# A change to a kernel

A Trainium2 kernel in Tile. Each change is traced through the code before it is run; then its result is given, and at the end why.

## The inputs

From the reference program:

~~~python
kernel_name = 'mk_conv_preact_d2_conv_nchw512_3b9ad1'
~~~

The reference program's inputs, by name, type and shape:

~~~text
x: float32 [8, 512, 48, 48]
L0_conv_Wq: float32 [512, 512]
L0_conv_bq: float32 [512]
L0_conv_Wkv: float32 [1024, 512]
L0_conv_bkv: float32 [1024]
L1_conv_in_proj_w: float32 [4, 512, 128]
L1_conv_conv_w: float32 [4, 256, 4]
L1_conv_conv_b: float32 [4, 256]
L1_conv_x_proj_w: float32 [4, 40, 256]
L1_conv_dt_proj_w: float32 [4, 256, 8]
L1_conv_dt_proj_b: float32 [4, 256]
L1_conv_A_log: float32 [4, 256, 16]
L1_conv_D: float32 [4, 256]
L1_conv_out_proj_w: float32 [4, 128, 256]
~~~

## The kernel

This version passes the check below. Parts that the changes do not touch are left out, as marked.

~~~python
from contextlib import ExitStack
import numpy as np
import concourse.bass as bass
import concourse.tile as tile
from concourse import mybir
from concourse._compat import with_exitstack
F32 = mybir.dt.float32
AF = mybir.ActivationFunctionType
ALU = mybir.AluOpType
AX = mybir.AxisListType
PSUM = bass.MemoryType.PSUM
DRAM = bass.MemoryType.DRAM
P = 128
T = 128
LC = 384
NG = 2
SLOTS = 8
TAIL = 128
BANKS = 6
DEPTH = 3
LEAD = 11
ALONE = 4
BEFORE, PERIOD, DENSE, FIRST = 62, 16, 11, -110
C_ID, C_MASK, C_GRP, C_ALL, C_TRI, C_SEL, C_END = 0, 128, 256, 384, 512, 640, 642
def constants():
    c = np.zeros((P, C_END), np.float32)
    p = np.arange(P)
    c[:, C_ID : C_ID + P] = p[:, None] == p[None, :]
    c[:, C_MASK : C_MASK + P] = p[:, None] <= p[None, :]
    c[:, C_GRP : C_GRP + P] = np.where(p[:, None] // 16 == p[None, :] // 16, 1.0 / 16.0, 0.0)
    same = p[:, None] % 64 == p[None, :] % 64
    c[:, C_ALL : C_ALL + P] = same
    c[:, C_TRI : C_TRI + P] = same & (p[:, None] // 64 <= p[None, :] // 64)
    for e in range(2):
        c[e * 64 : e * 64 + 64, C_SEL + e] = 1.0
    return c
@with_exitstack
def attention_then_mamba_kernel(
# ... lines 39 to 54 left out
):
    nc = tc.nc
    B, _, L = x.shape
    NS = 16
    NC = L // LC
    assert L % LC == 0 and LC % T == 0
    cpool = ctx.enter_context(tc.tile_pool(name="consts", bufs=1))
    wpool = ctx.enter_context(tc.tile_pool(name="weights", bufs=1))
    apool = ctx.enter_context(tc.tile_pool(name="attention", bufs=1))
    mpool = ctx.enter_context(tc.tile_pool(name="mamba", bufs=2))
    small = ctx.enter_context(tc.tile_pool(name="small", bufs=2))
    dpool = ctx.enter_context(tc.tile_pool(name="scratch", bufs=4, space=DRAM))
    ps1 = ctx.enter_context(tc.tile_pool(name="ps1", bufs=1, space=PSUM))
    psx = ctx.enter_context(tc.tile_pool(name="psx", bufs=1, space=PSUM))
    psy = ctx.enter_context(tc.tile_pool(name="psy", bufs=1, space=PSUM))
    cst = cpool.tile([P, C_END], F32, name="cst")
# ... lines 71 to 75 left out
    k_tri = cst[:, C_TRI : C_TRI + P]
    hsel = cst[:, C_SEL : C_SEL + 2]
    pair_sum = k_all[:, 0:64]
    wq_sb = cpool.tile([P, 4, 1536], F32, name="wq_sb")
    bqkv_sb = cpool.tile([P, 12], F32, name="bqkv_sb")
    nc.sync.dma_start(out=bqkv_sb, in_=bqkv)
    def load_projections(o):
        src = wqkv.rearrange("(t p) c -> p t c", p=P)
        for j in range(3):
            cols = slice(j * 512 + o * P, j * 512 + (o + 1) * P)
            nc.sync.dma_start(out=wq_sb[:, :, cols], in_=src[:, :, cols])
    power = cpool.tile([P, 4], F32, name="power")
    nc.gpsimd.memset(power, -0.5)
    dbcs = [cpool.tile([64, LC], F32, name=f"dbc_{i}") for i in range(2)]
    for t in dbcs:
        nc.gpsimd.memset(t[32:64, :], 1.0)
    drs = [cpool.tile([P, 2, 1 + LC], F32, name=f"dr_{i}") for i in range(2)]
    for t in drs:
        nc.gpsimd.memset(t[:, :, 0:1], 0.0)
    spare = [ps1.tile([P, 512], F32, name=f"bank{i}") for i in range(BANKS)]
    class Banks:
        def __init__(self):
            self.held = []
        def __call__(self):
            self.held.append(spare.pop(0))
            return self.held[-1]
        def free(self, n=1):
            for _ in range(n):
                spare.append(self.held.pop(0))
    stores, half_no = [], [0]
    def save(out, in_):
        stores.append((half_no[0], out, in_))
    def flush(every=True):
        while stores and (every or stores[0][0] <= half_no[0] - 2):
            _, o, i = stores.pop(0)
            nc.sync.dma_start(out=o, in_=i)
    def group_norm(stats, n, name, bufs):
        bank = Banks()
        yield "1", 1
        mv = small.tile([P, n, 2], F32, tag=f"mv{n}", name=f"mv_{name}", bufs=1)
        for ct in range(n):
            nc.vector.bn_aggr(mv[:, ct, :], stats[:, ct].rearrange("p c s -> p (c s)"))
        mean_ps = bank()
        nc.tensor.matmul(mean_ps[:, 0:n], grp, mv[:, :, 0], start=True, stop=True)
        yield "1", 0
        gm = small.tile([P, 3, n], F32, tag=f"gm{n}", name=f"gm_{name}", bufs=1)
        nc.vector.tensor_copy(gm[:, 0, :], mean_ps[:, 0:n])
        bank.free()
        nc.vector.tensor_sub(gm[:, 1, :], mv[:, :, 0], gm[:, 0, :])
        nc.vector.tensor_mul(gm[:, 2, :], gm[:, 1, :], gm[:, 1, :])
        nc.vector.tensor_add(gm[:, 2, :], gm[:, 2, :], mv[:, :, 1])
        yield "0", 1
        var_ps = bank()
        nc.tensor.matmul(var_ps[:, 0:n], grp, gm[:, 2, :], start=True, stop=True)
        yield "1", 0
        nc.vector.tensor_scalar_add(gm[:, 2, :], var_ps[:, 0:n], 1e-5)
        bank.free()
        norm = small.tile([P, 3, n], F32, tag=f"norm{n}", name=f"norm_{name}", bufs=bufs)
        nc.gpsimd.tensor_tensor(norm[:, 0, :], gm[:, 2, :], power[:, 0:n], ALU.pow)
# ... lines 135 to 140 left out
        )
        return norm
    norms, xns, x1s, done, ksums = {}, {}, {}, {}, {}
    def statistics(b):
        xv = x[b].rearrange("(t p) l -> p t l", p=P)
        stats = small.tile([P, 4, NC, 6], F32, tag="stats_a", name=f"stats_a{b}", bufs=1)
        if b == 0:
            xs = []
            def load(c):
                t = mpool.tile([P, 4, 1 + LC], F32, tag="u", name=f"xs_{c}", bufs=5)[:, :, 0:LC]
                nc.sync.dma_start(out=t, in_=xv[:, :, c * LC : (c + 1) * LC])
                xs.append(t)
# ... lines 153 to 174 left out
    def piece(b, i):
        ct, c = i // NC, i % NC
        xs = apool.tile([P, LC], F32, tag="xs", name=f"xs_{b}_{i}", bufs=2)
        nc.sync.dma_start(out=xs, in_=x[b][ct * P : (ct + 1) * P, c * LC : (c + 1) * LC])
        return xs
    fetched = {}
    def fetch(m):
        if m == len(parts):
            return
        b, o, c = parts[m]
        if (o, c) == (0, 0):
            xns[b] = dpool.tile([512, L], F32, tag="xn", name=f"xn_{b}", bufs=B)
            x1s[b] = dpool.tile([512, L], F32, tag="x1", name=f"x1_{b}", bufs=B)
        xn = apool.tile([P, 4, LC], F32, tag="xn", name=f"xn_{b}_{o}_{c}", bufs=2)
        src = (x[b] if o == 0 else xns[b]).rearrange("(t p) l -> p t l", p=P)
        nc.sync.dma_start(out=xn, in_=src[:, :, c * LC : (c + 1) * LC])
        fetched[m] = xn
    read, passes = [0], {}
    def chunk(m):
        b, o, c = parts[m]
        n = f"{b}_{o}_{c}"
        bank = Banks()
        NT = LC // T
        cols, tile_rows = slice(c * LC, (c + 1) * LC), slice(o * P, (o + 1) * P)
        subs = [slice(i * T, (i + 1) * T) for i in range(NT)]
        heads_of = [slice(par * 64, par * 64 + 64) for par in range(2)]
        def at(j, gap=1):
            return times[m] + j, gap
        def new(tag, bufs=1, shape=(P, LC)):
            return apool.tile(list(shape), F32, tag=tag, name=f"{tag}_{n}", bufs=bufs)
        def project(j):
            ps = bank()[:, 0:LC]
            for kt in range(4):
                nc.tensor.matmul(
                    ps,
                    wq_sb[:, kt, j * 512 + o * P : j * 512 + (o + 1) * P],
                    xn[:, kt, :],
                    start=(kt == 0),
                    stop=(kt == 3),
                )
            return ps, bqkv_sb[:, j * 4 + o : j * 4 + o + 1]
        def feature(ps, bias):
            ex = new("ex", 2)
            nc.scalar.activation(ex, ps, AF.Exp, bias=bias)
            nc.scalar.activation(ps, ps, AF.Relu, bias=bias)
            return ex
        if o == 0:
            yield at(-4), 0
            while b not in norms or m not in fetched:
                yield "1w", 0
            xn, norm = fetched.pop(m), norms[b]
            for ct in range(4):
                if ct:
# ... lines 228 to 231 left out
                    norm[:, 0, ct : ct + 1],
                    norm[:, 1, ct : ct + 1],
                    ALU.mult,
                    ALU.add,
                )
            save(xns[b].rearrange("(t p) l -> p t l", p=P)[:, :, cols], xn)
        yield at(0), 1
        if o:
            xn = fetched.pop(m)
        if c == 0:
            passes[b, o] = (
                small.tile([P, 4, 64], F32, tag="S", name=f"S_{b}_{o}", bufs=2),
                small.tile([P, 1, NC, 6], F32, tag="stats_m", name=f"stats_m{b}_{o}", bufs=2),
                None
                if o == 3
                else dpool.tile([64, L], F32, tag="ksum", name=f"ksum_{b}_{o}", bufs=3 * B),
# ... lines 248 to 250 left out
        if o:
            before = new("before")
            for h in heads_of:
                nc.sync.dma_start(out=before[h], in_=passes[b, o - 1][2][:, cols])
        qp, qb = project(0)
        yield at(1), 0
        ex = feature(qp, qb)
        yield at(2), 0
        q = new("q", 2)
        nc.vector.scalar_tensor_tensor(q, ex, 1.0, qp, ALU.min, ALU.add)
        bank.free()
        yield at(2, 0), 1
        kp, kb = project(1)
        yield at(3), 0
        ex = feature(kp, kb)
        yield at(4), 0
        k = new("k", 2)
        nc.vector.scalar_tensor_tensor(k, ex, 1.0, kp, ALU.min, ALU.add)
        bank.free()
        yield at(4, 0), 1
        vp, vb = project(2)
        yield at(6), 0
        vT = new("vT")
        nc.scalar.activation(vT, vp, AF.Identity, bias=vb)
        bank.free()
        yield at(7), 1
        kc = bank()[:, 0:LC]
        nc.tensor.matmul(kc, k_tri, k, start=True, stop=(o == 0))
        if o:
            nc.tensor.matmul(kc, ident, before, start=False, stop=True)
        yield at(8), 0
        if ksum is not None:
            kept = new("kept")
            nc.scalar.copy(kept[64:128], kc[64:128])
            save(ksum[:, cols], kept[64:128])
        yield at(9), 0
        pr = new("pr")
        nc.vector.tensor_mul(pr, q, kc)
        bank.free()
        yield at(9, 0), 2
        turned = []
        for src in (k, vT):
            ps = bank()[:, 0:LC].rearrange("p (i t) -> p i t", i=NT)
            for i in range(NT):
                nc.tensor.transpose(ps[:, i, :], src[:, subs[i]], ident)
            turned.append(ps)
        yield at(10), 0
        kl, v = new("kl", 1, (P, NT, P)), new("v", 1, (P, NT, P))
        nc.scalar.copy(kl, turned[0])
        nc.scalar.copy(v, turned[1])
        bank.free(2)
        yield at(11), 1
        more = NT if c + 1 < NC else NT - 1
        ds = bank()[:, 0 : NT * 64].rearrange("p (i d) -> p i d", i=NT)
        for i in range(more):
            for h in heads_of:
                nc.tensor.matmul(ds[h, i, :], kl[:, i, h], v[:, i, h], start=True, stop=True)
        yield at(12), 0
        while read[0] < m:
            yield "1w", 0
        place = range(NT + 1) if c % 2 == 0 else range(NT, -1, -1)
        for i in range(more):
            if c == 0 and i == 0:
                nc.vector.tensor_copy(S[:, place[1], :], ds[:, 0, :])
            else:
                nc.vector.tensor_add(S[:, place[i + 1], :], S[:, place[i], :], ds[:, i, :])
        bank.free()
        yield at(12, 0), 1
        den = bank()[:, 0 : 2 * NT]
        for i in range(NT):
            nc.tensor.matmul(den[:, 2 * i : 2 * i + 2], pr[:, subs[i]], hsel, start=True, stop=True)
        yield at(13), 0
        rd = small.tile([P, 2 * NT], F32, tag="rd", name=f"rd_{n}", bufs=1)
        nc.vector.tensor_scalar_add(rd, den, 1e-10)
        bank.free()
        nc.vector.reciprocal(rd, rd)
        yield at(14), 0
        rdb = new("rdb", 1, (P, 2 * NT, 64))
        nc.scalar.copy(rdb, rd.unsqueeze(2).to_broadcast([P, 2 * NT, 64]))
        yield at(15), 1
        rb = bank()[:, 0:LC].rearrange("p (i t) -> p i t", i=NT)
        for i in range(NT):
            nc.tensor.transpose(
                rb[:, i, :], rdb[:, 2 * i : 2 * i + 2, :].rearrange("p e d -> p (e d)"), ident
            )
        yield at(17), 0
        nc.vector.tensor_mul(q, q, rb.rearrange("p i t -> p (i t)"))
        bank.free()
        xr = new("xr")
        nc.sync.dma_start(out=xr, in_=x[b][tile_rows, cols])
        yield at(18), 2
        scs = [bank()[:, 0:LC].rearrange("p (i t) -> p i t", i=NT) for h in heads_of]
        for i in range(NT):
            for h, sc in zip(heads_of, scs):
                nc.tensor.matmul(sc[:, i, :], k[h, subs[i]], q[h, subs[i]], start=True, stop=True)
        yield at(20), 0
        sms = []
        for par, sc in enumerate(scs):
            sm = new(f"sm{par}", 1, (P, NT, T))
            nc.vector.tensor_mul(sm, sc, mask.unsqueeze(1).to_broadcast([P, NT, T]))
            sms.append(sm)
        bank.free(2)
        yield at(21), 1
        ops = bank()[:, 0:LC]
        for i in range(NT):
            old = c > 0 or i > 0
            for h, sm in zip(heads_of, sms):
                if old:
                    nc.tensor.matmul(
                        ops[h, subs[i]], S[h, place[i], :], q[h, subs[i]], start=True, stop=False
                    )
            for h, sm in zip(heads_of, sms):
                nc.tensor.matmul(ops[h, subs[i]], v[:, i, h], sm[:, i, :], start=not old, stop=True)
        read[0] = m + 1
        yield at(23), 0
        nc.vector.tensor_add(xr, xr, ops)
        bank.free()
        nc.vector.bn_stats(stats[:, 0, c, :], xr)
        save(x1s[b][tile_rows, cols], xr)
        if c + 1 == NC:
            norm = yield from group_norm(stats, 1, f"m{b}_{o}", 8)
            flush()
            done[b, o] = norm
    class Stream:
        def __init__(self, z, samples):
            self.z, self.samples = z, samples
            self.xi = cpool.tile([P, 3 + L], F32, name=f"xi_{z}")
            nc.gpsimd.memset(self.xi[:, 0:3], 0.0)
            self.b = None
            self.block = -1
            self.ready = 0
        def weights(self):
            n, z, s = self.n, self.z, self.s
            wi = wpool.tile([P, 512], F32, tag=f"wi{z}", name=f"wi_{n}")
            nc.sync.dma_start(out=wi, in_=win[s])
            wk = wpool.tile([P, 4, 256], F32, tag=f"wk{z}", name=f"wk_{n}")
            nc.sync.dma_start(
                out=wk.rearrange("p k d -> p (k d)"), in_=wconv[s].to_broadcast([P, 1024])
            )
            wo = wpool.tile([P, 2, P], F32, tag=f"wo{z}", name=f"wo_{n}")
            nc.sync.dma_start(out=wo, in_=wout[s])
            wx = wpool.tile([P, 2, 40], F32, tag=f"wx{z}", name=f"wx_{n}")
            nc.sync.dma_start(out=wx, in_=wxp[s])
            wd = wpool.tile([64, 256], F32, tag=f"wd{z}", name=f"wd_{n}")
            nc.sync.dma_start(out=wd[32:40, :], in_=wdt[s])
            nc.sync.dma_start(out=wd[40:41, :], in_=bdt[s])
            pv = wpool.tile([P, 4], F32, tag=f"pv{z}", name=f"pv_{n}")
            nc.sync.dma_start(out=pv[:, 0:2], in_=bconv[s])
            nc.sync.dma_start(out=pv[:, 2:4], in_=dskip[s])
            av = wpool.tile([P, 4, NS // 2], F32, tag=f"av{z}", name=f"av_{n}")
            nc.sync.dma_start(out=av, in_=alog[s])
            self.w = wi, wk, wo, wx, wd, pv, av
        def scale_weights(self):
            wi, wk, wo, wx, wd, pv, av = self.w
            yield "2", 0
            nc.scalar.activation(av, av, AF.Exp)
            for k in range(4):
                yield "1", 0
                nc.gpsimd.tensor_tensor(wk[:, k, :], wk[:, k, :], wi[:, 0:256], ALU.mult)
            nc.gpsimd.tensor_scalar_mul(av, av, -1.0)
            self.scaled = True
        def move_on(self):
# ... lines 413 to 421 left out
            self.state = small.tile(
                [P, 2, NS // 2, 2], F32, tag=f"state{self.z}", name=f"state_{self.n}", bufs=1
            )
            self.fsum = small.tile([P, NC], F32, tag=f"fsum{self.z}", name=f"fsum_{self.n}", bufs=1)
            self.fm = dpool.tile([P, L], F32, tag="fm", name=f"fm_{self.n}")
# ... lines 427 to 429 left out
        def pass_on(self):
            xi = self.xi
            old = None
            if self.b is not None:
                old = self.b, self.s, self.n, self.fm
                wt = small.tile([P, 4], F32, tag="wt", name=f"wt_{self.n}")
# ... lines 436 to 452 left out
            if not last:
                if self.fresh:
                    self.sums = norm[:, 2, :]
                else:
                    sums = small.tile([P, 2], F32, tag="sums", name=f"sums_{self.n}", bufs=3)
# ... lines 458 to 464 left out
            def loads(c):
                fu = xb = xa = None
                cols = slice(c * LC, (c + 1) * LC)
                if not last:
                    xb = mpool.tile([P, LC], F32, tag="xb", name=f"xb_{self.n}_{c}")
                    nc.sync.dma_start(out=xb, in_=x1s[self.b][s * P : (s + 1) * P, cols])
                if old is not None:
                    fu = mpool.tile([P, LC], F32, tag="fu", name=f"fu_{old[2]}_{c}")
                    nc.sync.dma_start(out=fu, in_=old[3][:, cols])
                    xa = mpool.tile([P, LC], F32, tag="xo", name=f"xo_{old[2]}_{c}")
                    nc.sync.dma_start(out=xa, in_=x1s[old[0]][old[1] * P : (old[1] + 1) * P, cols])
                return fu, xb, xa
            now = loads(0)
            for c in range(NC):
# ... lines 479 to 490 left out
                if old is not None:
                    yield "1", 0
                    if c + 1 < NC:
                        now = loads(c + 1)
                    nc.gpsimd.tensor_tensor(fu, fu, xi[:, icols], ALU.add)
                    yield "1", 0
                    if not last and self.fresh:
                        nc.scalar.activation(xi[:, icols], xb, AF.Identity, **normed)
                    elif not last:
                        nc.gpsimd.tensor_tensor(xi[:, icols], xb, fu, ALU.add)
                    self.ready = c + 1
                    yield "1", 0
                    nc.gpsimd.tensor_tensor(xa, xa, fu, ALU.add)
                    save(out[old[0], old[1] * P : (old[1] + 1) * P, cols], xa)
                else:
                    yield "1", 0
                    if c + 1 < NC:
                        now = loads(c + 1)
                self.ready = c + 1
    class Job:
        def __init__(self, stream, index, start):
            self.stream, self.block, self.c, self.start = stream, index // NC, index % NC, start
            self.B, self.C, self.dr, self.dxr = {}, {}, {}, {}
        def prepare(self):
            st, c = self.stream, self.c
            n = self.n = f"{st.n}_{c}"
            self.w = wi, wk, wo, wx, wd, pv, av = st.w
            self.state, self.fsum, self.fm = st.state, st.fsum, st.fm
            xi, c0 = st.xi, c * LC
            bank = Banks()
            def conv(h):
                xc = bank()[:, 0:LC]
                for k in range(4):
                    nc.tensor.matmul(
                        xc,
                        wk[:, k, h * P : (h + 1) * P],
                        xi[:, c0 + k : c0 + k + LC],
                        start=(k == 0),
                        stop=(k == 3),
                    )
                return xc
            def gate(h):
                zp = bank()[:, 0:LC]
                nc.tensor.matmul(
                    zp,
                    wi[:, 256 + h * P : 256 + (h + 1) * P],
                    xi[:, c0 + 3 : c0 + 3 + LC],
                    start=True,
                    stop=True,
                )
                return zp
            while converting or not st.scaled:
                yield "1w", 0
            converting.append(n)
            yield "1", 1
            xc0 = conv(0)
            yield "2", 2
            xc1 = conv(1)
            zp0 = gate(0)
            yield "1", 0
            xs = self.xs = mpool.tile([P, 2, LC], F32, tag="xs", name=f"xs_{n}")
            sz = self.sz = [
                mpool.tile([P, LC], F32, tag="sz", name=f"sz_{n}_{h}", bufs=5) for h in range(2)
            ]
            ahead(DEPTH + 2)
            nc.scalar.activation(xs[:, 0, :], xc0, AF.Silu, bias=pv[:, 0:1])
            bank.free()
            zp1 = gate(1)
            nc.scalar.activation(xs[:, 1, :], xc1, AF.Silu, bias=pv[:, 1:2])
            nc.scalar.activation(sz[0], zp0, AF.Silu)
            nc.scalar.activation(sz[1], zp1, AF.Silu)
            converting.clear()
            bank.free(3)
            yield "1", 1
            dps = bank()
            for h in range(2):
                nc.tensor.matmul(
                    dps[0:40, 0:LC], wx[:, h, :], xs[:, h, :], start=(h == 0), stop=(h == 1)
                )
            dbc = dbcs[self.start // SLOTS % 2]
            yield "1", 0
            nc.scalar.copy(dbc[0:40, :], dps[0:40, 0:LC])
            bank.free()
            scr = dpool.tile([2 * NS, LC], F32, tag="scr", name=f"scr_{n}")
            save(scr, dbc[0 : 2 * NS, :])
            yield "1", 2
            vps = []
            for h in range(2):
                vp = bank()[:, 0:LC]
                nc.tensor.matmul(
                    vp, wd[32:41, h * P : (h + 1) * P], dbc[32:41, :], start=True, stop=True
                )
                vps.append(vp)
            while spreading:
                yield "1w", 0
            spreading.append(n)
            yield "1", 0
            delta = mpool.tile([P, 2, LC], F32, tag="delta", name=f"delta_{n}", bufs=1)
            ahead(DEPTH + 2)
            for h in range(2):
                nc.scalar.activation(delta[:, h, :], vps[h], AF.Softplus)
            bank.free(2)
            yield "2", 0
            def spread(what):
                s = dpool.tile([256, LC], F32, tag="dscr", name=f"{what}_{n}", bufs=6)
                nc.sync.dma_start(out=s.rearrange("(h p) l -> p h l", h=2), in_=delta)
                return s.rearrange("(h g d) l -> h d g l", h=2, g=2)
            dsrc = spread("dscr")
            src = scr.rearrange("(q i m f) l -> q m i (f l)", q=4, m=2, i=2)
            def pairs(t, rows):
                for i in range(2):
                    nc.sync.dma_start(out=t[i * 64 : i * 64 + 64], in_=rows)
            def steps(h):
                self.dr[h] = drs[h]
                pairs(self.dr[h][:, :, 1 : 1 + LC], dsrc[h])
            def scaled(h):
                self.dxr[h] = mpool.tile([P, 2, LC], F32, tag="dxr", name=f"dxr_{n}_{h}")
                pairs(self.dxr[h], xsrc[h])
            def rows(m, q):
                t = mpool.tile([P, NG, LC], F32, tag="BC"[m], name=f"{'BC'[m]}_{n}_{q}", bufs=4)
                for i in range(2):
                    nc.sync.dma_start(
                        out=t[i * 64 : i * 64 + 64].rearrange("p j l -> p (j l)"),
                        in_=src[q, m, i].partition_broadcast(64),
                    )
                (self.B, self.C)[m][q] = t
            for h in range(2):
                yield "1", 0
                nc.gpsimd.tensor_tensor(delta[:, h, :], delta[:, h, :], xs[:, h, :], ALU.mult)
            first = 2 * self.start
            yield "2", 0
            xsrc = spread("xscr")
            spreading.clear()
            yield first - 7, 0
            flush()
            steps(0)
            rows(0, 0)
# ... lines 628 to 630 left out
            rows(0, 1)
            self.prepared = True
            yield first - 3, 0
            rows(0, 2)
# ... lines 635 to 642 left out
            yield first + 2, 0
            rows(1, 2)
            yield first + 3, 0
            steps(1)
            yield first + 4, 0
            rows(1, 3)
        prepared = closed = False
        def inputs(self, h):
            self.dxp = psx.tile([P, 2, LC - TAIL], F32, tag="dxp", name=f"dxp_{self.n}_{h}")
            nc.scalar.copy(self.dxp, self.dxr[h][:, :, 0 : LC - TAIL])
        def skip(self, h):
            self.yp = yp
            nc.scalar.activation(
                yp[:, 0:LC], self.xs[:, h, :], AF.Copy, scale=self.w[5][:, 2 + h : 3 + h]
            )
        def last_product(self, s):
            shape, cols = [P, NG, 2, TAIL], slice(LC - TAIL, LC)
            u = mpool.tile([P, NG, 2, 1 + LC], F32, tag="u", name=f"u_{self.n}_{s}", bufs=5)
            if self.c:
                h, q = s // 4, s % 4 * NG
                nc.scalar.copy(u[:, :, :, 0], self.state[:, h, q : q + NG, :])
            nc.gpsimd.tensor_tensor(
                u[:, :, :, 1 + LC - TAIL :],
                self.B[s % 4][:, :, cols].unsqueeze(2).to_broadcast(shape),
                self.dxr[s // 4][:, :, cols].unsqueeze(1).to_broadcast(shape),
                ALU.mult,
            )
            return u
        def product(self, s, u):
            shape, cols = [P, NG, 2, LC - TAIL], slice(0, LC - TAIL)
            nc.vector.tensor_mul(
                u[:, :, :, 1 : 1 + LC - TAIL],
                self.B[s % 4][:, :, cols].unsqueeze(2).to_broadcast(shape),
                self.dxp.unsqueeze(1).to_broadcast(shape),
            )
        def decay(self, s, i):
            h, q, j, g = s // 4, s % 4 * NG, i // 2, i % 2
            dA = spare.pop(0)
            cols = slice(0 if self.c else 1, 1 + LC)
            nc.scalar.activation(
                dA[:, cols],
                self.dr[h][:, g, cols],
                AF.Exp,
                scale=self.w[6][:, 2 * h + g, q + j : q + j + 1],
            )
            return dA
        def scan(self, s, i, u, dA):
            j, g = i // 2, i % 2
            cols = slice(0 if self.c else 1, 1 + LC)
            nc.vector.tensor_tensor_scan(
                u[:, j, g, cols],
                dA[:, cols],
                u[:, j, g, cols],
                0.0,
                ALU.mult,
                ALU.add,
            )
            spare.append(dA)
        def weigh(self, s, u):
            h, q = s // 4, s % 4 * NG
            if self.c + 1 < NC:
                nc.gpsimd.tensor_copy(self.state[:, h, q : q + NG, :], u[:, :, :, LC])
            h = u[:, :, :, 1:]
            nc.gpsimd.tensor_tensor(
                h, h, self.C[s % 4].unsqueeze(2).to_broadcast([P, NG, 2, LC]), ALU.mult
            )
        def gather(self, s, u):
            for j in range(NG):
                for g in range(2):
                    nc.tensor.matmul(
                        self.yp[g * 64 : g * 64 + 64, 0:LC],
                        pair_sum,
                        u[:, j, g, 1:],
                        start=False,
                        stop=(s % 4 == 3 and j == NG - 1),
                        skip_group_check=True,
                    )
        def gated(self, h):
            if h == 0:
                self.yz = mpool.tile([P, 2, LC], F32, tag="yz", name=f"yz_{self.n}", bufs=1)
            nc.vector.tensor_mul(self.yz[:, h, :], self.yp[:, 0:LC], self.sz[h])
        def project(self):
            self.bank = Banks()
            self.xm = self.bank()
            for h in range(2):
                nc.tensor.matmul(
                    self.xm[:, 0:LC],
                    self.w[2][:, h, :],
                    self.yz[:, h, :],
                    start=(h == 0),
                    stop=(h == 1),
                )
        def maximum(self):
            c = self.c
            fg = mpool.tile([P, LC], F32, tag="fg", name=f"fg_{self.n}", bufs=1)
            nc.vector.scalar_tensor_tensor(
                fg,
                self.xm[:, 0:LC],
                1.0,
                self.stream.xi[:, 3 + c * LC : 3 + (c + 1) * LC],
                ALU.mult,
                ALU.max,
                accum_out=self.fsum[:, c : c + 1],
            )
            self.bank.free()
            save(self.fm[:, c * LC : (c + 1) * LC], fg)
    yp = psy.tile([P, 512], F32, name="yp")
    nc.tensor.matmul(yp[:, 0:LC], ident, cst[:, 0:LC], start=True, stop=True)
    streams = [Stream(z, list(range(z, B, 2))) for z in range(2)]
    turns = [1, 0, 1, 0, 1, 1, 0, 1, 0, 1, 0, 0]
    total = 4 * NC * (B // 2)
    jobs, count = [], [0, 0]
    while min(count) < total:
        z = 0 if len(jobs) < ALONE else turns[(len(jobs) - ALONE) % len(turns)]
        if count[z] == total:
            z = 1 - z
        jobs.append(Job(streams[z], count[z], len(jobs) * SLOTS))
        count[z] += 1
    slots = SLOTS * len(jobs)
    class Task:
        def __init__(self, gen, start=0, before=None):
            self.gen, self.stages, self.last, self.start = gen, 0, half_no[0], start
            self.before = before
            self.need = next(gen, None)
        def step(self):
            self.stages += 1
            self.last = half_no[0]
            self.need = next(self.gen, None)
        def fits(self):
            before = self.before
            if before is not None and before.need is not None and before.stages < self.stages + 6:
                return False
            return self.need[1] <= len(spare)
        def due(self):
            when = self.need[0]
            if isinstance(when, tuple):
                return half_no[0] >= when[0] and half_no[0] - self.last >= when[1]
            if isinstance(when, int):
                return half_no[0] >= when
            return half_no[0] - self.last >= int(when[0])
        def finish(self):
            while self.need is not None:
                self.step()
    converting, spreading = [], []
    tasks, heads = [], []
    def first_scan(b, o):
        own = [j.start for j in jobs if j.stream is streams[b % 2]]
        return own[(b // 2 * 4 + o) * NC]
    parts, times = [], []
    for b, o in sorted(((b, o) for b in range(B) for o in range(4)), key=lambda t: first_scan(*t)):
        for c in range(NC):
            when = 2 * first_scan(b, o) - BEFORE - (NC - 1 - c) * PERIOD
            times.append(max(when, times[-1] + DENSE) if times else FIRST)
            parts.append((b, o, c))
    def finale(job):
        yield "0", 1
        job.project()
        yield "1", 0
        job.maximum()
        if job.c == NC - 1:
            yield from job.stream.pass_on()
    begun, put, counted = 0, 0, list(range(1, B))
    def begin(latest):
        nonlocal begun, put
        while counted and times[parts.index((counted[0], 0, 0))] - 64 <= half_no[0]:
            tasks.append(Task(statistics(counted.pop(0))))
        while put < len(parts) and times[put] - 6 <= half_no[0]:
            put += 1
            heads.append(Task(chunk(put - 1), before=heads[-1] if heads else None))
        while (
            begun < len(jobs)
            and jobs[begun].start <= latest
            and jobs[begun].stream.block == jobs[begun].block
            and jobs[begun].stream.ready > jobs[begun].c
        ):
            tasks.append(Task(jobs[begun].prepare(), jobs[begun].start))
            begun += 1
    def prune():
        tasks[:] = [t for t in tasks if t.need is not None]
        heads[:] = [t for t in heads if t.need is not None]
    def beside(half):
        half_no[0] = half
        flush(every=False)
        begin(half // 2 + LEAD)
        for t in heads:
            if t.need is not None and t.need[1] == 0 and t.fits() and t.due():
                t.step()
        held = False
        for t in tasks + heads:
            while t.need is not None and t.due():
                if not t.fits() or held and t.need[1]:
                    held = held or t.need[1] > len(spare)
                    break
                t.step()
        prune()
    def hurry(k, ready):
        for _ in range(1000):
            flush()
            begin(k)
            if ready():
                break
            moved = False
            for t in heads + tasks:
                if t.need is not None and t.fits() and (t.start <= k and t in tasks or t.due()):
                    need = t.need
                    t.step()
                    moved = moved or t.need != need or need[0] != "1w"
            if not moved:
                half_no[0] += 1
            prune()
        assert ready()
    def at(k):
        return jobs[k // SLOTS], k % SLOTS
    def apart(k):
        return k % SLOTS == 0 and k > 0 and at(k)[0].c == 0 and at(k)[0].stream is at(k - 1)[0].stream
    us, decays, waiting = {}, [], []
    todo = 0
    primed = set()
    def ahead(n):
        nonlocal todo
        while len(decays) < n and spare and todo < 4 * slots:
            k = todo // 4
            if apart(k) and k not in primed:
                break
            job, s = at(k)
            if not job.prepared or s // 4 not in job.dr:
                break
            decays.append(job.decay(s, todo % 4))
            todo += 1
    def close(k):
        job = at(k)[0]
        while waiting:
            waiting.pop(0)()
        job.gated(1)
        job.closed = True
        tasks.insert(0, Task(finale(job)))
    def prime(k):
        job, s = at(k)
        hurry(k, lambda: job.prepared)
        primed.add(k)
        job.inputs(0)
        for r in range(2):
            us[k + r] = job.last_product(s + r)
        job.product(s, us[k])
        ahead(DEPTH)
    def slot(k):
        job, s = at(k)
        end = k + 1 == slots or apart(k + 1)
        if not end:
            j, r = at(k + 1)
            j.product(r, us[k + 1])
        before = jobs[k // SLOTS - 1] if k >= SLOTS else None
        if s == 2 and before is not None and not before.closed:
            before.gated(1)
            tasks.insert(0, Task(finale(before)))
        elif s == 6:
            job.gated(0)
        beside(2 * k)
        for i in range(4):
            job.scan(s, i, us[k], decays.pop(0))
            if i == 0 and s in (2, 6):
                job.skip(s // 4)
            ahead(DEPTH)
            if i == 1:
                if len(waiting) > 1:
                    waiting.pop(0)()
                if s == 2:
                    job.inputs(1)
                elif s == 6 and k + 2 < slots and not apart(k + 2):
                    j = at(k + 2)[0]
                    if not j.prepared:
                        hurry(k + 2, lambda: j.prepared)
                    j.inputs(0)
                if not end and k + 2 < slots and not apart(k + 2):
                    j, r = at(k + 2)
                    us[k + 2] = j.last_product(r)
                beside(2 * k + 1)
        u = us[k]
        job.weigh(s, u)
        waiting.append(lambda: at(k)[0].gather(s, us.pop(k)))
        if end:
            close(k)
            if k + 1 < slots:
                prime(k + 1)
            else:
                hurry(slots, lambda: not tasks)
                flush()
    with tc.manual_schedule():
        half_no[0] = FIRST - 6
        for st in streams:
            tasks.append(Task(st.pass_on()))
        Task(statistics(0)).finish()
        for half in range(FIRST - 6, 0):
            beside(half)
        prime(0)
# ... lines 938 to 954 left out
):
    import concourse.bacc as bacc
    from concourse.bass_utils import run_bass_kernel_spmd
    def lay(a):
        return np.ascontiguousarray(a)
    def halves(a):
        a = np.asarray(a)
        return lay(np.swapaxes(a.reshape((4, 2, P) + a.shape[2:]), 1, 2))
    x = np.asarray(x)
    B, C, H, W = x.shape
# ... lines 965 to 993 left out
    args = [
        nc.dram_tensor(k, v.shape, mybir.dt.from_np(v.dtype), kind="ExternalInput").ap()
        for k, v in arrays.items()
    ]
    args.append(nc.dram_tensor("out_0", (B, C, H * W), F32, kind="ExternalOutput").ap())
# ... lines 999 to 1003 left out
~~~

## The check

Each version is built for the chip and then run in the instruction-level simulator with its race detector on. The run must end, and the outputs must be finite and agree with the reference within bounds. A version can fail by a data race, a semaphore race, a deadlock, NaN or inf, wrong values, a read of memory that it has not written, or a refusal by the build. The simulator fills memory that was never written with NaN and refuses most reads of bytes that still belong to an earlier tile. Tile gives a tile its slot at its first write; tiles of one tag take their slots in the order in which the code first writes them, while other ready work may be reordered; a deadlock over slots is found when the kernel is built.

## Change 1, to the kernel above

~~~diff
--- before.py
+++ after.py
@@ -20,7 +20,7 @@
 DEPTH = 3
 LEAD = 11
 ALONE = 4
-BEFORE, PERIOD, DENSE, FIRST = 62, 16, 11, -110
+BEFORE, PERIOD, DENSE, FIRST = 67, 16, 11, -116
 C_ID, C_MASK, C_GRP, C_ALL, C_TRI, C_SEL, C_END = 0, 128, 256, 384, 512, 640, 642
 def constants():
     c = np.zeros((P, C_END), np.float32)
@@ -93,15 +93,20 @@
     for t in drs:
         nc.gpsimd.memset(t[:, :, 0:1], 0.0)
     spare = [ps1.tile([P, 512], F32, name=f"bank{i}") for i in range(BANKS)]
+    cooling = {}
+    def free_banks(n):
+        return len(spare) >= n and all(cooling.get(b.name, -1000) < half_no[0] for b in spare[:n])
     class Banks:
         def __init__(self):
             self.held = []
         def __call__(self):
             self.held.append(spare.pop(0))
             return self.held[-1]
-        def free(self, n=1):
+        def free(self, n=1, hot=False):
             for _ in range(n):
-                spare.append(self.held.pop(0))
+                b = self.held.pop(0)
+                cooling[b.name] = half_no[0] if hot else -1000
+                spare.append(b)
     stores, half_no = [], [0]
     def save(out, in_):
         stores.append((half_no[0], out, in_))
@@ -273,21 +278,21 @@
         vT = new("vT")
         nc.scalar.activation(vT, vp, AF.Identity, bias=vb)
         bank.free()
-        yield at(7), 1
+        yield at(6, 0), 1
         kc = bank()[:, 0:LC]
         nc.tensor.matmul(kc, k_tri, k, start=True, stop=(o == 0))
         if o:
             nc.tensor.matmul(kc, ident, before, start=False, stop=True)
-        yield at(8), 0
+        yield at(7), 0
         if ksum is not None:
             kept = new("kept")
             nc.scalar.copy(kept[64:128], kc[64:128])
             save(ksum[:, cols], kept[64:128])
-        yield at(9), 0
+        yield at(8), 0
         pr = new("pr")
         nc.vector.tensor_mul(pr, q, kc)
         bank.free()
-        yield at(9, 0), 2
+        yield at(8, 0), 2
         turned = []
         for src in (k, vT):
             ps = bank()[:, 0:LC].rearrange("p (i t) -> p i t", i=NT)
@@ -295,17 +300,29 @@
                 nc.tensor.transpose(ps[:, i, :], src[:, subs[i]], ident)
             turned.append(ps)
         yield at(10), 0
-        kl, v = new("kl", 1, (P, NT, P)), new("v", 1, (P, NT, P))
+        kl, v = new("kl", 1, (P, NT, P)), new("v", 2, (P, NT, P))
         nc.scalar.copy(kl, turned[0])
         nc.scalar.copy(v, turned[1])
         bank.free(2)
-        yield at(11), 1
+        yield at(10, 0), 1
+        den = bank()[:, 0 : 2 * NT]
+        for i in range(NT):
+            nc.tensor.matmul(den[:, 2 * i : 2 * i + 2], pr[:, subs[i]], hsel, start=True, stop=True)
+        yield at(12), 0
+        rd = small.tile([P, 2 * NT], F32, tag="rd", name=f"rd_{n}", bufs=1)
+        nc.vector.tensor_scalar_add(rd, den, 1e-10)
+        bank.free()
+        nc.vector.reciprocal(rd, rd)
+        yield at(12, 0), 1
         more = NT if c + 1 < NC else NT - 1
         ds = bank()[:, 0 : NT * 64].rearrange("p (i d) -> p i d", i=NT)
         for i in range(more):
             for h in heads_of:
                 nc.tensor.matmul(ds[h, i, :], kl[:, i, h], v[:, i, h], start=True, stop=True)
-        yield at(12), 0
+        yield at(13), 0
+        rdb = new("rdb", 1, (P, 2 * NT, 64))
+        nc.scalar.copy(rdb, rd.unsqueeze(2).to_broadcast([P, 2 * NT, 64]))
+        yield at(14), 0
         while read[0] < m:
             yield "1w", 0
         place = range(NT + 1) if c % 2 == 0 else range(NT, -1, -1)
@@ -315,25 +332,13 @@
             else:
                 nc.vector.tensor_add(S[:, place[i + 1], :], S[:, place[i], :], ds[:, i, :])
         bank.free()
-        yield at(12, 0), 1
-        den = bank()[:, 0 : 2 * NT]
-        for i in range(NT):
-            nc.tensor.matmul(den[:, 2 * i : 2 * i + 2], pr[:, subs[i]], hsel, start=True, stop=True)
-        yield at(13), 0
-        rd = small.tile([P, 2 * NT], F32, tag="rd", name=f"rd_{n}", bufs=1)
-        nc.vector.tensor_scalar_add(rd, den, 1e-10)
-        bank.free()
-        nc.vector.reciprocal(rd, rd)
-        yield at(14), 0
-        rdb = new("rdb", 1, (P, 2 * NT, 64))
-        nc.scalar.copy(rdb, rd.unsqueeze(2).to_broadcast([P, 2 * NT, 64]))
-        yield at(15), 1
+        yield at(14, 0), 1
         rb = bank()[:, 0:LC].rearrange("p (i t) -> p i t", i=NT)
         for i in range(NT):
             nc.tensor.transpose(
                 rb[:, i, :], rdb[:, 2 * i : 2 * i + 2, :].rearrange("p e d -> p (e d)"), ident
             )
-        yield at(17), 0
+        yield at(16), 0
         nc.vector.tensor_mul(q, q, rb.rearrange("p i t -> p (i t)"))
         bank.free()
         xr = new("xr")
@@ -350,7 +355,7 @@
             nc.vector.tensor_mul(sm, sc, mask.unsqueeze(1).to_broadcast([P, NT, T]))
             sms.append(sm)
         bank.free(2)
-        yield at(21), 1
+        yield at(22), 1
         ops = bank()[:, 0:LC]
         for i in range(NT):
             old = c > 0 or i > 0
@@ -362,7 +367,7 @@
             for h, sm in zip(heads_of, sms):
                 nc.tensor.matmul(ops[h, subs[i]], v[:, i, h], sm[:, i, :], start=not old, stop=True)
         read[0] = m + 1
-        yield at(23), 0
+        yield at(24), 0
         nc.vector.tensor_add(xr, xr, ops)
         bank.free()
         nc.vector.bn_stats(stats[:, 0, c, :], xr)
@@ -529,51 +534,36 @@
                         stop=(k == 3),
                     )
                 return xc
-            def gate(h):
-                zp = bank()[:, 0:LC]
-                nc.tensor.matmul(
-                    zp,
-                    wi[:, 256 + h * P : 256 + (h + 1) * P],
-                    xi[:, c0 + 3 : c0 + 3 + LC],
-                    start=True,
-                    stop=True,
-                )
-                return zp
+            def at(j, gap=1):
+                return 2 * self.start + j, gap
             while converting or not st.scaled:
                 yield "1w", 0
             converting.append(n)
-            yield "1", 1
+            yield at(-22, 0), 1
             xc0 = conv(0)
-            yield "2", 2
+            yield at(-20), 1
             xc1 = conv(1)
-            zp0 = gate(0)
-            yield "1", 0
+            yield at(-18), 0
             xs = self.xs = mpool.tile([P, 2, LC], F32, tag="xs", name=f"xs_{n}")
-            sz = self.sz = [
-                mpool.tile([P, LC], F32, tag="sz", name=f"sz_{n}_{h}", bufs=5) for h in range(2)
-            ]
             ahead(DEPTH + 2)
             nc.scalar.activation(xs[:, 0, :], xc0, AF.Silu, bias=pv[:, 0:1])
-            bank.free()
-            zp1 = gate(1)
             nc.scalar.activation(xs[:, 1, :], xc1, AF.Silu, bias=pv[:, 1:2])
-            nc.scalar.activation(sz[0], zp0, AF.Silu)
-            nc.scalar.activation(sz[1], zp1, AF.Silu)
+            bank.free(2, hot=True)
             converting.clear()
-            bank.free(3)
-            yield "1", 1
+            tasks.append(Task(self.gates()))
+            yield at(-17), 1
             dps = bank()
             for h in range(2):
                 nc.tensor.matmul(
                     dps[0:40, 0:LC], wx[:, h, :], xs[:, h, :], start=(h == 0), stop=(h == 1)
                 )
             dbc = dbcs[self.start // SLOTS % 2]
-            yield "1", 0
+            yield at(-16), 0
             nc.scalar.copy(dbc[0:40, :], dps[0:40, 0:LC])
             bank.free()
             scr = dpool.tile([2 * NS, LC], F32, tag="scr", name=f"scr_{n}")
             save(scr, dbc[0 : 2 * NS, :])
-            yield "1", 2
+            yield at(-15), 2
             vps = []
             for h in range(2):
                 vp = bank()[:, 0:LC]
@@ -584,13 +574,13 @@
             while spreading:
                 yield "1w", 0
             spreading.append(n)
-            yield "1", 0
+            yield at(-13), 0
             delta = mpool.tile([P, 2, LC], F32, tag="delta", name=f"delta_{n}", bufs=1)
             ahead(DEPTH + 2)
             for h in range(2):
                 nc.scalar.activation(delta[:, h, :], vps[h], AF.Softplus)
-            bank.free(2)
-            yield "2", 0
+            bank.free(2, hot=True)
+            yield at(-11), 0
             def spread(what):
                 s = dpool.tile([256, LC], F32, tag="dscr", name=f"{what}_{n}", bufs=6)
                 nc.sync.dma_start(out=s.rearrange("(h p) l -> p h l", h=2), in_=delta)
@@ -615,10 +605,10 @@
                     )
                 (self.B, self.C)[m][q] = t
             for h in range(2):
-                yield "1", 0
+                yield at(h - 11, h), 0
                 nc.gpsimd.tensor_tensor(delta[:, h, :], delta[:, h, :], xs[:, h, :], ALU.mult)
             first = 2 * self.start
-            yield "2", 0
+            yield at(-8), 0
             xsrc = spread("xscr")
             spreading.clear()
             yield first - 7, 0
@@ -646,6 +636,25 @@
             steps(1)
             yield first + 4, 0
             rows(1, 3)
+        def gates(self):
+            bank, sz, zs = Banks(), [], []
+            yield (2 * self.start - 9, 1), 2
+            for h in range(2):
+                zs.append(bank()[:, 0:LC])
+                nc.tensor.matmul(
+                    zs[h],
+                    self.w[0][:, 256 + h * P : 256 + (h + 1) * P],
+                    self.stream.xi[:, 3 + self.c * LC : 3 + (self.c + 1) * LC],
+                    start=True,
+                    stop=True,
+                )
+            yield (2 * self.start - 7, 1), 0
+            ahead(DEPTH + 2)
+            for h in range(2):
+                sz.append(mpool.tile([P, LC], F32, tag="sz", name=f"sz_{self.n}_{h}", bufs=5))
+                nc.scalar.activation(sz[h], zs[h], AF.Silu)
+            bank.free(2, hot=True)
+            self.sz = sz
         prepared = closed = False
         def inputs(self, h):
             self.dxp = psx.tile([P, 2, LC - TAIL], F32, tag="dxp", name=f"dxp_{self.n}_{h}")
@@ -772,7 +781,7 @@
             before = self.before
             if before is not None and before.need is not None and before.stages < self.stages + 6:
                 return False
-            return self.need[1] <= len(spare)
+            return free_banks(self.need[1])
         def due(self):
             when = self.need[0]
             if isinstance(when, tuple):
@@ -795,7 +804,7 @@
             times.append(max(when, times[-1] + DENSE) if times else FIRST)
             parts.append((b, o, c))
     def finale(job):
-        yield "0", 1
+        yield "1", 1
         job.project()
         yield "1", 0
         job.maximum()
@@ -831,7 +840,7 @@
         for t in tasks + heads:
             while t.need is not None and t.due():
                 if not t.fits() or held and t.need[1]:
-                    held = held or t.need[1] > len(spare)
+                    held = held or not free_banks(t.need[1])
                     break
                 t.step()
         prune()
@@ -892,19 +901,18 @@
             j, r = at(k + 1)
             j.product(r, us[k + 1])
         before = jobs[k // SLOTS - 1] if k >= SLOTS else None
-        if s == 2 and before is not None and not before.closed:
-            before.gated(1)
-            tasks.insert(0, Task(finale(before)))
-        elif s == 6:
-            job.gated(0)
+        turn = s in (2, 6)
         beside(2 * k)
         for i in range(4):
             job.scan(s, i, us[k], decays.pop(0))
-            if i == 0 and s in (2, 6):
-                job.skip(s // 4)
             ahead(DEPTH)
             if i == 1:
-                if len(waiting) > 1:
+                if s == 2 and before is not None and not before.closed:
+                    before.gated(1)
+                    tasks.insert(0, Task(finale(before)))
+                elif s == 6:
+                    job.gated(0)
+                if not turn and len(waiting) > 1:
                     waiting.pop(0)()
                 if s == 2:
                     job.inputs(1)
@@ -917,6 +925,10 @@
                     j, r = at(k + 2)
                     us[k + 2] = j.last_product(r)
                 beside(2 * k + 1)
+        if turn:
+            job.skip(s // 4)
+            if len(waiting) > 1:
+                waiting.pop(0)()
         u = us[k]
         job.weigh(s, u)
         waiting.append(lambda: at(k)[0].gather(s, us.pop(k)))
~~~

### Trace

1. The diff, hunk by hunk.
   - Constants: `BEFORE` 62→67, `FIRST` −110→−116, so attention chunks start earlier.
   - `cooling` and `free_banks`: a bank freed `hot` may not be taken again by a task in the same half. Touches the `spare` list of six PSUM banks.
   - `chunk`: kc, kept, pr move earlier; den/rd move ahead of ds; rdb ahead of the S update; rb earlier; ops 21→22, xr 23→24; tag `v` gets `bufs` 2.
   - `prepare`: gates removed, waits become absolute halves, conv banks freed hot.
   - New generator `gates`: two banks, tag `sz`, sets `self.sz`.
   - `fits` and `held` use `free_banks`; `finale` waits "1" instead of "0".
   - `slot`: `gated` moves to i == 1; in slots 2 and 6 `skip` and the pending gather move after the scans.

2. Bank bookkeeping. `b.name` is read on objects made by `ps1.tile([P, 512], F32, name=f"bank{i}")`. `scan` returns the same objects through `spare.append(dA)`, so keys stay consistent if a tile exposes the name it was given; the printed code does not show that attribute in use. With n = 0 the test is `len(spare) >= 0` and an empty `all`, so zero-bank stages always pass it. A bank that a decay took while hot keeps an old stamp, which only gets older.

3. Can cooling stall the build-time loops for ever? `beside` sets `half_no[0] = half`, and a bank cooled at h fits at h + 1. In `hurry`, a blocked pass executes `half_no[0] += 1` when nothing moved. After a `hurry` that ran ahead, `beside` puts the half back, so a stamp can lie in the future for a few halves; that delays tasks and ends when the half passes it. It does not change data dependencies.

4. `chunk` bank order. `free` pops the oldest. Sequence: q 0–2, k 2–4, v 4–6, kc 6–8, two turned 8–10, den 10–12, ds 12–14, rb 14–16, two scs 18–20, ops 22–24. Each set is freed before the next is taken, so each `bank.free` returns the intended bank. den is read by `rd` before its free; ds is read by the S adds before theirs; rb is read before `q` is scaled.

5. Names in the moved chunk code. den reads `pr` (written at 8) and `hsel`; `rdb` reads `rd` (written at 12); `more` is set in the ds stage before the S loop uses it; `place` is set before ops. Nothing is read before its writer. The `while read[0] < m` wait still stands ahead of the S writes, so chunk m's S does not overtake the S reads of m − 1.

6. Lifetimes with chunks `DENSE` = 11 apart. kl: 10 to 12. rd: 12 to 13. rdb: 13 to 14. pr: 8 to 10. All are shorter than 11. v is written at 10 and last read by ops at 22, while the next chunk writes at 21; one buffer would collide, and `new("v", 2, ...)` covers it, with the third chunk writing at 32.
   q, two buffers: written at 2, last read at 22; the chunk two later writes at 24. That margin is two halves, down from three.

7. xr, one buffer: loaded at 16, saved at 24, and its store is issued by `flush(every=False)` once `stores[0][0] <= half_no[0] - 2`, at 26. The next dense chunk loads its xr at 27. Would a late ops invert them on the SP queue, with a load waiting for a store behind it? ops at 23 or 24 still leaves the save at 24 or 25, so the store precedes. It takes ops three halves late, with the next chunk not late itself. The `before.stages < self.stages + 6` test also holds the next chunk's load until the earlier chunk is about finished.
   Dense spacing follows from `max(when, times[-1] + DENSE)`. With, for example, NC = 6, times run −116, −105, … up to about 16, then the third block's `when` gives 16-half spacing. Most of that lies before half 0, before the scans begin. Chunks use 24 bank-halves each, about 2.2 banks at spacing 11. The inversion is possible in principle and not shown to occur.

8. `prepare`. `at` is a local function returning a tuple; `ahead` still resolves the outer `at(k)`, since it is a closure of the kernel. Tuples are accepted by `due`. Banks: xc0, xc1, freed with `free(2, hot=True)`; dps, free one; two vps, free two. The order matches. The first step at −22 agrees with `LEAD` = 11 slots. The spread of delta at −11 precedes the in-place Pool multiplies, and `xsrc` at −8 follows both.
   xs has two buffers: job n+2 writes at 32 − 18 = +14 relative to job n's start. Job n's last reader, `skip(1)`, is now emitted after `beside(13)` and before `beside(14)`. The order holds, barely.

9. A `hurry` sits in slot 6 before the moved skip. It can step the next job freely, but job n+2 only if `t.due()`, that is, after the half climbs from 12 to 14 in passes that move nothing. It is entered only if the next job is still unprepared two slots before its start; its schedule reaches `prepared` around −7 to −3. No line forces this.

10. `gates`. `tasks.append(Task(self.gates()))` happens while `tasks + heads`, a fresh list, is iterated, so the append is safe, and pruning keeps it. `self.w` was set at the head of `prepare`. Does xi chunk c still hold this block's data at −9? xi is rewritten only in `pass_on`, reached from `finale` of the block's last job, after its `gated`, which needs `self.sz`. All that block's gates are emitted by then.
    `wi` has one slot. `weights` loads all seven tensors at once, including `wo`, which `project` reads last; the call in `move_on` is left out, so only this bound is shown.

11. Is `self.sz` set in time? gates takes banks at −9 and sets sz at −7; `gated(0)` reads it at half 12: 19 halves of slack. In `hurry` its `start` is 0, so it is stepped at once.
    sz has five buffers. Job n's are read at slots 6 and 10; n+1 writes from slot 4.5, n+2 from 12.5. At most four are live.

12. yp order. At the start of slot 2 pending gathers are [0, 1] of this job; the prior job's slot 7 gather went out in slot 1. At i == 1 `before.gated(1)` reads yp; after the scans `skip(0)` writes it, then gather 0 accumulates. Slot 6: gather 3 went out in slot 5, then gated(0), skip(1), gather 4. The read, overwrite and accumulate order is kept. Slots 3–5 and 7 pop as before; `close` empties [6, 7] and then gates.
    The Trainium skill's PSUM page says an accumulating matmul adds onto ScalarE data where the written bit is set; the initial `ident` matmul covers all of `yp[:, 0:LC]`, and later gathers never use `start=True`.

13. u, five buffers, was the sharpest concern: in slot k = 2 or 6, `last_product` for k + 2 now precedes gather(k − 2). Live tiles are k − 2 through k + 2, exactly five. The slot wanted is that of k − 3, whose gather went out in slot k − 1, which is 1 or 5 and no turn. Slot k + 1 wants k − 2's, emitted at the end of slot k. No cycle.
    yz has one buffer: finale(n) projects from half 5, and n+1's `gated(0)` writes at 12. Ordered.

14. Space. v adds 3·128·4 = 1536 bytes per partition. For an assumed NC = 6: consts about 54,900, weights 17,312, attention 41,472, mamba 92,240, small about 3,900; about 209,800 against about 212,800. Within 5 KiB, with some lines unseen, yet it fits. PSUM is 6 + 1 + 1 banks, unchanged.

15. Weighing. No certain fault was found. The riskiest new access is the `u` write for k + 2 ahead of gather(k − 2), closed by `bufs=5` and the slot k − 1 pop. What remains is a slot deadlock if ops of a dense chunk slips three halves, plus the tight space total. The forecast is that it passes.

Verdict before the run: it passes the check (chance of passing: 73 in 100).

### Result

The version deadlocked.

~~~text
DeadlockException: Deadlock detected!
Tile q_0_1_0_1740 (needed by I-1741, InstTensorScalarPtr from kernel.py::265) is waiting for a slot of tag 'q' of pool 'attention' (bufs=2); all of that tag's slots are held by q_1_0_4_1330, q_1_0_5_1528.
If the tiles on a line above must be live at the same time, raise bufs= for their tag or give some of them another tag.
  line 1011, in kernel: with tile.TileContext(nc) as tc:
~~~

## Trying a fix

The first write of `q_0_1_0` at line 265 finds both `q` slots held. By the printed turns and NC = 6, `q_1_0_4` is chunk 10 at -6, with `ops` due at half 16, and `q_0_1_0` is chunk 12 at 16, writing at 18. Bank arithmetic likely delays chunk 10: conv banks from halves 10 to 14, then `dps` and `vps`, compete with three decays, and `tasks` precede `heads`, so `ops` reaches about 19. The `BEFORE` and `FIRST` line sets this density; `yield at(22), 1` leaves two halves. The repair tried here orders chunk m's `q` after chunk m-2's `ops`. A wait before its bank costs no SBUF and also covers `v`; a third buffer would not. The same slip threatens single-buffer `xr`: its load can precede the previous save or store, so the patch adds a save count and a flush.

~~~diff
--- before.py
+++ after.py
@@ -195,5 +195,5 @@
         nc.sync.dma_start(out=xn, in_=src[:, :, c * LC : (c + 1) * LC])
         fetched[m] = xn
-    read, passes = [0], {}
+    read, passes = [0, 0], {}
     def chunk(m):
         b, o, c = parts[m]
@@ -242,4 +242,6 @@
             save(xns[b].rearrange("(t p) l -> p t l", p=P)[:, :, cols], xn)
         yield at(0), 1
+        while read[0] < m - 1:
+            yield "1w", 1
         if o:
             xn = fetched.pop(m)
@@ -342,4 +344,7 @@
         nc.vector.tensor_mul(q, q, rb.rearrange("p i t -> p (i t)"))
         bank.free()
+        while read[1] < m:
+            yield "1w", 0
+        flush()
         xr = new("xr")
         nc.sync.dma_start(out=xr, in_=x[b][tile_rows, cols])
@@ -373,4 +378,5 @@
         nc.vector.bn_stats(stats[:, 0, c, :], xr)
         save(x1s[b][tile_rows, cols], xr)
+        read[1] = m + 1
         if c + 1 == NC:
             norm = yield from group_norm(stats, 1, f"m{b}_{o}", 8)
~~~

Every reader of chunk m-2's `q` and `v` is now emitted before chunk m takes a bank, and the previous `xr` store precedes the next `xr` load. No tile grows. Waiting chunks depend only on earlier chunks, so the waits form no cycle. The risks are a later attention schedule, stage counts raised by the waits, which loosen the six-stage test for `before` or `kept`, and a space or job-side slot fault that the first message hid. A pass is more likely than not. Chance of passing: 66 in 100.

The patched version passed the check.

The run confirms that ordering chunk m's `q` after chunk m−2's `ops` clears the deadlock; the patched version was not run on a chip. The `xr` wait and `flush()` are unproven: no message names `xr`. They add order and may issue stores earlier than planned. The halves given for this pair rest on NC = 6 and on the printed turns. The delay of `ops` by busy banks is inferred, since no message states the half at which `ops` was written. "The `BEFORE` and `FIRST` line sets this density" is false: `DENSE` stays 11, and that line only shifts the pair from 0 and 22.

## Why change 1 failed

A slot passes to a new tile only after the old tile's last use has finished, and `tc.manual_schedule()` keeps the written order on each engine, so here that last use must not sit, directly or through another engine or a bank, behind the new tile's first write. The `before` test does not enforce this for `q`: it compares adjacent chunks by six stages, far short of `ops` two chunks back, and `read[0] < m` stands later, at the S update. Before the change only the timetable protected the pair, with `ops` at 21 and the new write at 24.

On a chip. The build stops while the instructions are being ordered, so no program exists and nothing reaches a chip.

The trace in hindsight. Step 6 went wrong. It computed "That margin is two halves, down from three" for `q` and left it there, although `due` sets only an earliest half and `ops` also needs a bank. Counting steps against `before.stages < self.stages + 6` would have shown that the test permits chunk m's `q` long before chunk m−2's `ops`.

Step 7 considered lateness only for `xr`, and step 15 repeated its bound of three halves. For `q` a slip of two suffices, because the first loop of `beside` serves zero-bank stages. Step 7 also leaned on most dense chunks lying before half 0, yet this pair meets at halves 16 to 18, when scans hold banks. The `xr` inversion it feared was not what the message reported; the patched version orders that pair too, so its run does not show whether that guard was needed.

To carry over. When a change to a software pipeline narrows the nominal gap between a tile's last read and the write that reuses its slot, check whether a guard enforces that order; here a timetable whose stages can slip for lack of banks was the only thing keeping two `q` buffers enough.
